# A change to a kernel

A Trainium2 kernel in Tile for eight cores. Each change is traced through the code before it is run; then its result is given, and at the end why.

## The inputs

From the reference program:

~~~python
kernel_name = 'mk_conv_preact_d1_conv_nhwc64_5c4015'
_drawn_inputs = setup_float32
def setup_float32(seed: int = 0):
    np.random.seed(seed)
    _w = jnp.asarray
    def _rec_inputs():
        import jax
        import jax.numpy as jnp
        _gk = jax.random.key(0)
        x = -0.0004039 + 1 * jax.random.normal(jax.random.fold_in(_gk, 1), (1, 512, 384, 64), jnp.float32)
        return x
    x = _rec_inputs()
    def _L0_conv_setup():
        import jax, jax.numpy as jnp
        import numpy as np
        INF = 1000000000.0
        EPS = 1e-05
        def layer_norm(x, g, b):
            mu = jnp.mean(x, axis=-1, keepdims=True)
            var = jnp.mean(jnp.square(x - mu), axis=-1, keepdims=True)
            return (x - mu) * jax.lax.rsqrt(var + EPS) * g + b
        key = jax.random.key(0)
        ks = jax.random.split(key, 12)
        B, S, N = (1, 512, 384)
        c_in, c_hid, c_z, H = (64, 32, 128, 8)
        d = c_hid * H
        sc = lambda fan: 1.0 / np.sqrt(fan)
        return {'m': jax.random.normal(ks[0], (B, S, N, c_in), jnp.float32), 'z': jax.random.normal(ks[1], (B, N, N, c_z), jnp.float32), 'mask': jnp.ones((B, N, N), jnp.float32), 'gamma_m': jnp.ones((c_in,), jnp.float32), 'beta_m': jnp.zeros((c_in,), jnp.float32), 'gamma_z': jnp.ones((c_z,), jnp.float32), 'beta_z': jnp.zeros((c_z,), jnp.float32), 'w_z': jax.random.normal(ks[2], (c_z, H), jnp.float32) * sc(c_z), 'b_z': jnp.zeros((H,), jnp.float32), 'w_v': jax.random.normal(ks[3], (c_in, d), jnp.float32) * sc(c_in), 'b_v': jnp.zeros((d,), jnp.float32), 'w_g': jax.random.normal(ks[4], (c_in, d), jnp.float32) * sc(c_in), 'b_g': jnp.zeros((d,), jnp.float32), 'w_o': jax.random.normal(ks[5], (d, c_in), jnp.float32) * sc(d), 'b_o': jnp.zeros((c_in,), jnp.float32)}
    _L0_conv_all = _L0_conv_setup()
    _L0_conv_in = {k: v for k, v in _L0_conv_all.items() if k in ('z', 'mask', 'gamma_m', 'beta_m', 'gamma_z', 'beta_z', 'w_z', 'b_z', 'w_v', 'b_v', 'w_g', 'b_g', 'w_o', 'b_o', )}
    del _L0_conv_all
    return {
        "x": x,
        "L0_conv_z": _L0_conv_in["z"],
        "L0_conv_mask": _L0_conv_in["mask"],
        "L0_conv_gamma_m": _L0_conv_in["gamma_m"],
        "L0_conv_beta_m": _L0_conv_in["beta_m"],
        "L0_conv_gamma_z": _L0_conv_in["gamma_z"],
        "L0_conv_beta_z": _L0_conv_in["beta_z"],
        "L0_conv_w_z": _L0_conv_in["w_z"],
        "L0_conv_b_z": _L0_conv_in["b_z"],
        "L0_conv_w_v": _L0_conv_in["w_v"],
        "L0_conv_b_v": _L0_conv_in["b_v"],
        "L0_conv_w_g": _L0_conv_in["w_g"],
        "L0_conv_b_g": _L0_conv_in["b_g"],
        "L0_conv_w_o": _L0_conv_in["w_o"],
        "L0_conv_b_o": _L0_conv_in["b_o"],
    }
def setup_float32(seed=0):
    import zlib
    import numpy as np
    out = dict(_drawn_inputs(seed))
    spreads = {'L0_conv_gamma_m': (1.0, 0.6),
     'L0_conv_beta_m': (0.0, 0.1),
     'L0_conv_gamma_z': (1.0, 0.6),
     'L0_conv_beta_z': (0.0, 2.0),
     'L0_conv_b_z': (0.0, 2.0),
     'L0_conv_b_v': (0.0, 0.1),
     'L0_conv_b_g': (0.0, 2.0),
     'L0_conv_b_o': (0.0, 0.1)}
    factors = {}
    for name, (base, spread) in spreads.items():
        noise = np.random.default_rng([zlib.crc32(name.encode()), seed]).standard_normal(out[name].shape)
        drawn = base * np.exp(spread * noise) if base else spread * noise
        out[name] = jnp.asarray(drawn.astype(out[name].dtype))
    for name, factor in factors.items():
        out[name] = (out[name] * factor).astype(out[name].dtype)
    return out
def setup_inputs():
    return {k: jnp.asarray(v).astype(jnp.bfloat16) for k, v in setup_float32(0).items()}
~~~

## The kernel

This version passes the check below. Lines that stand in the diff are not repeated here, as marked.

~~~python
from contextlib import ExitStack
import ml_dtypes
import numpy as np
from concourse import mybir
from concourse.libnrt import ArmIdentity
from concourse.replica_groups import get_dma_mask_from_physical
BF = mybir.dt.bfloat16
F32 = mybir.dt.float32
ET = mybir.EngineType
AF = mybir.ActivationFunctionType
OP = mybir.AluOpType
AX = mybir.AxisListType
S = 64
# ... lines 14 to 22 stand in the diff
    return {
        "x": (None, c, None, None),
        "L0_conv_z": (None, c, None, None),
        "L0_conv_mask": (None, c, None),
    }
def _arm_of_logical():
    return {a.logical: a for a in (ArmIdentity(k, n=128) for k in range(128))}
def kernel(tc, ins, outs):
    nc = tc.nc
    out = outs[0]
    x = ins["x"]
    z = ins["L0_conv_z"]
    mask = ins["L0_conv_mask"]
    arms = _arm_of_logical()
    P64 = np.eye(64) - 1.0 / 64
    P128 = np.eye(128) - 1.0 / 128
    idx = np.arange(128)
    grp = ((idx[:, None] % 64) // 2 == (idx[None, :] % 64) // 2) / 32.0
    pbd = np.kron(np.eye(2), P64)
    pdup = np.concatenate([np.concatenate([P64, P64], 1)] * 2, 0)
    cf = np.concatenate([P128, grp, pbd, pdup], 1).astype(np.float32)
    hot = np.zeros((128, 2, 32))
    for par in range(2):
        for uh in range(2):
            hot[64 * uh:64 * uh + 64, par, 2 * par + uh] = 1.0 / 64
    onesz = np.zeros((128, 4, 32))
    for s_ in range(4):
        onesz[:, s_, 8 * s_:8 * s_ + 8] = 1.0 / 128
    spread = np.zeros((128, 2, 2, 128))
    for hf in range(2):
        for mi2 in range(2):
            for uh in range(2):
                for par in range(2):
                    spread[64 * hf + 32 * mi2 + 2 * par + uh, mi2, uh, 64 * par:64 * par + 64] = 1.0
    sel = np.zeros((128, 3, 4, 4, 8))
    for g_ in range(3):
        for sub in range(4):
            for t_ in range(4):
                sel[16 * g_ + 4 * sub + t_, g_, t_, sub, :] = 1.0
    cb = np.concatenate([a.reshape(128, -1) for a in (hot, onesz, spread, sel)], 1).astype(ml_dtypes.bfloat16)
    cf_t = nc.inline_tensor(cf, name="tab_f32")
    cb_t = nc.inline_tensor(cb, name="tab_bf16")
    with ExitStack() as st:
        cp = st.enter_context(tc.sbuf_pool(name="consts", bufs=1))
# ... lines 67 to 76 stand in the diff
            return vp.tile([128, 3072], BF, tag="v", name=name)
        def col(name):
            return ins["L0_conv_" + name][:].rearrange("(p o) -> p o", o=1)
        nc.scalar.preload_act_table_set("natural_log_exp_and_others")
        identt = cp.tile([128, 128], BF, name="ident")
        nc.gpsimd.memset(identt[:], 0.0)
        nc.gpsimd.affine_select(out=identt[:], in_=identt[:], compare_op=OP.not_equal, fill=1.0, base=0,
                                pattern=[[-1, 128]], channel_multiplier=1)
        ident = identt[:]
        XC = 8
        xa = []
        for i in range(S // XC):
            t = big.tile([96, XC * 256], BF, tag=f"xa{i}", name="xa")
            nc.sync.dma_start(out=t[:].rearrange("p (s f) -> p s f", s=XC),
                              in_=x[0, i * XC:(i + 1) * XC].rearrange("s (p j) c -> p s (j c)", j=4))
            xa.append(t[:].rearrange("p (s j c) -> p s j c", s=XC, j=4))
        vecs = cp.tile([128, 9], BF, name="vecs")
        wz = cp.tile([128, 8], BF, name="wz")
        wvg = cp.tile([64, 512], BF, name="wvg")
        wo = cp.tile([128, 2, 64], BF, name="wo")
        bo = cp.tile([128, 64], BF, name="bo")
        mk = cp.tile([48, N], BF, name="mk")
        cfs = cp.tile([128, 512], F32, name="cfs")
        cbs = cp.tile([128, cb.shape[1]], BF, name="cbs")
        nc.sync.dma_start(out=wz[:], in_=ins["L0_conv_w_z"][:, :])
        nc.sync.dma_start(out=cfs[:], in_=cf_t[:, :])
        nc.sync.dma_start(out=cbs[:], in_=cb_t[:, :])
        nc.sync.dma_start(out=wvg[:, 0:256], in_=ins["L0_conv_w_v"][:, :])
        nc.sync.dma_start(out=wvg[:, 256:512], in_=ins["L0_conv_w_g"][:, :])
        nc.gpsimd.dma_start(out=vecs[:, 2:3], in_=col("gamma_z"))
        nc.gpsimd.dma_start(out=vecs[0:64, 0:1], in_=col("gamma_m"))
        nc.gpsimd.dma_start(out=vecs[0:64, 1:2], in_=col("beta_m"))
        nc.gpsimd.dma_start(out=vecs[:, 3:4], in_=col("beta_z"))
        nc.gpsimd.dma_start(out=vecs[:, 8:9], in_=ins["L0_conv_b_z"][:].rearrange("(o h e) -> o h e", o=1, e=1).to_broadcast([16, 8, 1]))
        nc.gpsimd.dma_start(out=vecs[:, 4:6], in_=ins["L0_conv_b_v"][:].rearrange("(g p) -> p g", g=2))
        nc.gpsimd.dma_start(out=vecs[:, 6:8], in_=ins["L0_conv_b_g"][:].rearrange("(g p) -> p g", g=2))
        p128 = cfs[:, 0:128]
        grpm = cfs[:, 128:256]
        pbdm = cfs[:, 256:384]
        pdupm = cfs[:, 384:512]
        hots = cbs[:, 0:64].rearrange("p (s m) -> p s m", s=2)
        onesz_s = cbs[:, 64:192].rearrange("p (s m) -> p s m", s=4)
# ... lines 119 to 140 stand in the diff
            for uu in range(4):
                for j in range(4):
                    for par in range(2):
                        o_ = (uu % 2) * 384 + j * 96
                        nc.tensor.transpose(pt[64 * par:64 * par + 64, uu // 2, o_:o_ + 96], xa[u4][:, 2 * uu + par, j, :], ident[0:96, 0:96])
            u0 = u4 * 4
            nc.scalar.copy(out=xT[:, u0:u0 + 2, :].rearrange("p u (n j) -> p u j n", j=4),
# ... lines 148 to 289 stand in the diff
                xc = bank2("xc")
                for uh in range(2):
                    for par in range(2):
                        nc.tensor.matmul(xc[64 * uh:64 * uh + 64, par, 0:N], w1[64 * par:64 * par + 64, :],
                                         xT[64 * par:64 * par + 64, 2 * m + uh, :], start=True, stop=True)
# ... lines 295 to 308 stand in the diff
            bc = bank2("bc")
            for uh in range(2):
# ... lines 311 to 354 stand in the diff
            s0 = sum(CHUNKS[:ch])
            for arm in tc.SwitchCoreId([ET.Pool, ET.SP], n=128):
                r = arm.logical % 8
# ... lines 358 to 411 stand in the diff
                    for hg in range(2):
                        nc.tensor.matmul(po[:, par * 192 + j * 64:par * 192 + j * 64 + 64],
                                         og[:, hg, par, :].rearrange("p (n j) -> p j n", j=3)[:, j, :],
# ... lines 415 to 426 stand in the diff
~~~

## The check

Each version is built for the chip and then run in the instruction-level simulator with its race detector on. The run must end, and the outputs must be finite and agree with the reference within bounds. A version can fail by a data race, a semaphore race, a deadlock, NaN or inf, wrong values, a read of memory that it has not written, or a refusal by the build. The simulator fills memory that was never written with NaN and refuses most reads of bytes that still belong to an earlier tile. Tile gives a tile its slot at its first write; tiles of one tag take their slots in the order in which the code first writes them, while other ready work may be reordered; a deadlock over slots is found when the kernel is built. The race detector takes semaphore waits and drains, with what follows from them, as order. Queue order serves between TensorE's matmuls and transposes, except in the row-tile case below; on another engine it does not order a compute instruction's write after an earlier compute instruction's read, whatever the distance. It also counts as data races, when nothing orders them, two engines on one PSUM bank and 32-partition quadrant, reads included; two matmuls from different row tiles of one tiling mode into one bank and quadrant; and two Pool instructions in which different Q7 cores both read or both write the same 16 partitions, the cores being counted from each operand's start partition. A wait on an engine's compute instruction covers its earlier compute instructions. Most reads of SBUF or PSUM bytes last written under another tensor's name are refused, padding included.

## Change 1, to the kernel above

~~~diff
--- before.py
+++ after.py
@@ -14,9 +14,9 @@
 N = 384
 NQ = 48
 H = 8
-CHUNKS = [8] * 7 + [4, 4]
-VBUFS = 9
-LOOKAHEAD = 8
+CHUNKS = [8] * 7 + [4, 2, 2]
+VBUFS = 7
+LOOKAHEAD = 4
 NOSYNC = mybir.DependencyInfo(mybir.DependencyClass.NoSync, mybir.DependencyReason.DATA)
 def input_shard_spec():
     c = ("core_a", "core_b", "hbm")
@@ -67,10 +67,14 @@
         big = st.enter_context(tc.sbuf_pool(name="big", bufs=1))
         vp = st.enter_context(tc.sbuf_pool(name="vp", bufs=VBUFS))
         lp = st.enter_context(tc.sbuf_pool(name="lp", bufs=2))
-        psA = st.enter_context(tc.psum_pool(name="psA", bufs=4))
         psB = st.enter_context(tc.psum_pool(name="psB", bufs=2))
+        ps0 = ExitStack()
+        psC = ps0.enter_context(tc.psum_pool(name="psC", bufs=3))
+        psM = ps0.enter_context(tc.psum_pool(name="psM", bufs=1))
         def bank(name, dt=F32, w=512):
-            return psA.tile([128, w], dt, tag="a1", name=name)
+            return psM.tile([128, w], dt, tag="m1", name=name)
+        def accbank(name):
+            return psC.tile([128, 512], F32, tag="acc", name=name)
         def bank2(name, dt=F32, w=512):
             return psB.tile([128, 2, w], dt, tag="b2", name=name)
         def vtile(name):
@@ -119,22 +123,24 @@
         spreads = cbs[:, 192:704].rearrange("p (a u m) -> p a u m", a=2, u=2)
         sels = cbs[:, 704:1088].rearrange("p (g m) -> p g m", g=3)
         stats_all = cp.tile([128, 8, 2], F32, name="stats_all")
-        w_all = big.tile([128, 8, 3, H, NQ], BF, name="w_all")
+        w_all = big.tile([128, 3, 8, 3, H, 16], BF, name="w_all")
         stag = [nc.dram_tensor(f"stag{i}", [8, sc, 128, 192], BF, kind="Internal") for i, sc in enumerate(CHUNKS)]
         cc = st.enter_context(tc.collective(
             replica_groups=[list(range(8))],
-            shared_outs=[stats_all[:], w_all[:]] + [t[:] for t in stag],
-            sems=2 + len(CHUNKS)))
+            shared_outs=[stats_all[:]] + [w_all[:, g_] for g_ in range(3)] + [t[:] for t in stag],
+            sems=4 + len(CHUNKS)))
         zts = [vtile("zt") for _ in range(6)]
         def zload(c8):
             nc.sync.dma_start(out=zts[c8][:].rearrange("p (q f) -> p q f", q=8),
                               in_=z[0, c8 * 8:c8 * 8 + 8].rearrange("q (p j) c -> p q (j c)", j=3))
-        for c8 in range(3):
+        nc.sync.dma_start(out=mk[:], in_=mask[0])
+        for c8 in range(6):
             zload(c8)
-        nc.sync.dma_start(out=mk[:], in_=mask[0])
+        st.enter_context(tc.manual_schedule(engines={ET.PE, ET.Activation, ET.DVE}))
         xT = big.tile([128, 32, N], BF, name="xT")
-        bst = cp.tile([128, 24, 6], F32, name="bst")
-        acc = cp.tile([128, 2, 8], F32, name="acc")
+        bst = cp.tile([128, 28, 6], F32, name="bst")
+        acc = cp.tile([128, 2, 4], F32, name="acc")
+        nbn = 0
         junk = cp.tile([128, N], BF, name="junk")
         for u4 in range(8):
             pt = bank2("xt", BF, 1024)
@@ -148,142 +154,97 @@
                            in_=pt[:, 0, 0:768].rearrange("p (u j n) -> p u j n", u=2, j=4))
             nc.scalar.copy(out=xT[:, u0 + 2, :].rearrange("p (n j) -> p j n", j=4),
                            in_=pt[:, 1, 0:384].rearrange("p (j n) -> p j n", j=4))
-            nc.scalar.activation(out=xT[:, u0 + 3, :].rearrange("p (n j) -> p j n", j=4),
-                                 in_=pt[:, 1, 384:768].rearrange("p (j n) -> p j n", j=4), func=AF.Copy, accum_out=acc[:, 0, u4:u4 + 1])
-            nc.scalar.activation(out=junk[:], in_=pt[:, 1, 384:768], func=AF.Square, accum_out=acc[:, 1, u4:u4 + 1])
-            for uu in range(3):
-                lastbn = nc.vector.bn_stats(out=bst[:, u4 * 3 + uu, :], in_=xT[:, u0 + uu, :])
+            dst = xT[:, u0 + 3, :].rearrange("p (n j) -> p j n", j=4)
+            src = pt[:, 1, 384:768].rearrange("p (j n) -> p j n", j=4)
+            if u4 % 2:
+                nc.scalar.activation(out=dst, in_=src, func=AF.Copy, accum_out=acc[:, 0, u4 // 2:u4 // 2 + 1])
+                nc.scalar.activation(out=junk[:], in_=pt[:, 1, 384:768], func=AF.Square, accum_out=acc[:, 1, u4 // 2:u4 // 2 + 1])
+            else:
+                nc.scalar.copy(out=dst, in_=src)
+            for uu in range(4 - u4 % 2):
+                nc.vector.bn_stats(out=bst[:, nbn, :], in_=xT[:, u0 + uu, :])
+                nbn += 1
         mv = cp.tile([128, 4], F32, name="mv")
         nc.vector.bn_aggr(out=mv[:, 0:2], in_=bst[:].rearrange("p a b -> p (a b)"))
         nc.vector.scalar_tensor_tensor(out=mv[:, 1:2], in0=mv[:, 0:1], scalar=mv[:, 0:1], in1=mv[:, 1:2], op0=OP.mult, op1=OP.add)
         nc.vector.tensor_reduce(out=mv[:, 2:4], in_=acc[:], axis=AX.X, op=OP.add)
         nc.vector.tensor_scalar(out=mv[:, 2:4], in0=mv[:, 2:4], scalar1=1.0 / (32 * N), scalar2=None, op0=OP.mult)
         mine = cp.tile([128, 2], F32, name="mine")
-        imine = nc.vector.scalar_tensor_tensor(out=mine[:], in0=mv[:, 0:2], scalar=0.75, in1=mv[:, 2:4], op0=OP.mult, op1=OP.add)
+        nc.vector.scalar_tensor_tensor(out=mine[:], in0=mv[:, 0:2], scalar=28.0 / 32, in1=mv[:, 2:4], op0=OP.mult, op1=OP.add)
         i1 = cc.remote_dma_broadcast_einops(stats_all[:], mine[:], remote_sem=cc.sems[0], repeat="R p f -> S p R f")
         cc.wait_inc(cc.sems[0], i1, acquire=[stats_all[:]])
-        for c8 in range(3, 6):
-            nc.gpsimd.tensor_copy(out=zts[c8][0:1, 0:1], in_=mine[0:1, 0:1])
-            zload(c8)
         nc.gpsimd.dma_start(out=wo[:], in_=ins["L0_conv_w_o"][:, :].rearrange("(g p) c -> p g c", g=2))
         nc.gpsimd.dma_start(out=bo[:], in_=ins["L0_conv_b_o"][:].rearrange("(o c) -> o c", o=1).to_broadcast([128, 64]))
-        setup = ExitStack()
-        setup.enter_context(tc.issue_after(imine.ins))
         eps = cp.tile([128, 1], F32, name="eps")
         nc.vector.memset(eps[:], 1e-5)
         vf = cp.tile([128, 9], F32, name="vf")
         gwz = cp.tile([128, 8], F32, name="gwz")
         nc.vector.tensor_copy(out=vf[:, 2:3], in_=vecs[:, 2:3])
         nc.vector.tensor_scalar(out=gwz[:], in0=wz[:], scalar1=vf[:, 2:3], scalar2=None, op0=OP.mult)
-        pwz = bank2("pwz")[:, 0, :]
+        pwz = bank("pwz")
         nc.tensor.matmul(pwz[:, 0:8], p128, gwz[:], start=True, stop=True)
         wzp = cp.tile([128, 4, 32], BF, name="wzp")
         nc.gpsimd.memset(wzp[:], 0.0)
         for s_ in range(4):
             nc.vector.tensor_copy(out=wzp[:, s_, 8 * s_:8 * s_ + 8], in_=pwz[:, 0:8])
-        lnexp = []
-        mt = cp.tile([128, 3, N], F32, name="mt")
-        wmine = cp.tile([128, 3, H, NQ], BF, name="wmine")
-        zst = ExitStack()
-        zp = zst.enter_context(tc.sbuf_pool(name="zp", bufs=2))
-        zs = zst.enter_context(tc.sbuf_pool(name="zs", bufs=1))
-        lgs = []
-        def zgroup(g_):
-            pl, pm, pe = bank("pl"), bank("pm"), bank("pe")
-            for c4 in range(4):
-                zt = zts[2 * g_ + c4 // 2][:].rearrange("p (q j c) -> p q j c", q=8, j=3)
-                pz = bank2("pz", BF, 1024)
-                for q_ in range(4):
-                    for j in range(3):
-                        o_ = (q_ % 2) * 384 + j * 128
-                        nc.tensor.transpose(pz[:, q_ // 2, o_:o_ + 128], zt[:, (c4 % 2) * 4 + q_, j, :], ident)
-                zT = zp.tile([128, 4, N], BF, name="zT")
-                sq = zp.tile([128, 4, N], BF, name="sqz")
-                nc.vector.tensor_copy(out=zT[:].rearrange("p (a b) n -> p a (b n)", a=2), in_=pz[:, :, 0:768])
-                if c4 == 1:
-                    nc.gpsimd.tensor_tensor(out=sq[:], in0=zT[:], in1=zT[:], op=OP.mult)
-                else:
-                    nc.scalar.activation(out=sq[:], in_=zT[:], func=AF.Square)
-                for (pp, lhs, rhs) in ((pl, wzp, zT), (pm, onesz_s, zT), (pe, onesz_s, sq)):
-                    for t_ in range(4):
-                        nc.tensor.matmul(pp[32 * t_:32 * t_ + 32, 0:N], lhs[:, c4, :], rhs[:, t_, :], start=(c4 == 0), stop=(c4 == 3))
-            m2 = zs.tile([128, N], F32, name="m2")
-            nc.scalar.activation(out=m2[:], in_=pm[:, 0:N], func=AF.Square)
-            va = zs.tile([128, N], F32, name="va")
-            nc.vector.tensor_tensor(out=va[:], in0=pe[:, 0:N], in1=m2[:], op=OP.subtract)
-            sdz = zs.tile([128, N], F32, name="sdz")
-            nc.scalar.activation(out=sdz[:], in_=va[:], func=AF.Ln, bias=eps[:])
-            rz = zs.tile([128, N], F32, name="rz")
-            nc.scalar.activation(out=rz[:], in_=sdz[:], func=AF.Exp, scale=-0.5)
-            lg = zs.tile([128, N], F32, name="lg")
-            lg2 = zs.tile([128, N], F32, tag=f"lg2{g_}", name="lg2")
-            nmx = zs.tile([128, 1], F32, tag=f"nmx{g_}", name="nmx")
-            nc.vector.tensor_tensor(out=lg[:], in0=pl[:, 0:N], in1=rz[:], op=OP.mult)
-            nc.vector.scalar_tensor_tensor(out=lg2[:], in0=lg[:], scalar=bz[:], in1=mt[:, g_, :], op0=OP.add, op1=OP.add)
-            nc.vector.tensor_reduce(out=nmx[:], in_=lg2[:], axis=AX.X, op=OP.max, negate=True)
-            ex = zs.tile([128, N], F32, name="ex")
-            sm = zs.tile([128, 1], F32, name="sm")
-            lnexp.append(nc.scalar.activation(out=ex[:], in_=lg2[:], func=AF.Exp, bias=nmx[:], accum_out=sm[:]))
-            rs = zs.tile([128, 1], F32, name="rs")
-            nc.vector.reciprocal(out=rs[:], in_=sm[:])
-            wn = zs.tile([128, N], BF, name="wn")
-            nc.vector.tensor_scalar(out=wn[:].rearrange("p (n j) -> p j n", j=3), in0=ex[:].rearrange("p (j n) -> p j n", j=3), scalar1=rs[:], scalar2=None, op0=OP.mult)
-            pw = bank2("pw", BF, 1024)[:, 0, :]
-            for kt in range(3):
-                nc.tensor.transpose(pw[:, kt * 128:kt * 128 + 128], wn[:, kt * 128:kt * 128 + 128], ident)
-            for kt in range(3):
-                nc.vector.tensor_copy(
-                    out=wmine[:, kt, :, g_ * 16:g_ * 16 + 16].rearrange("p h (s t) -> p t s h", t=4),
-                    in_=pw[:, kt * 128:kt * 128 + 128].rearrange("p (t s h) -> p t s h", t=4, s=4))
         wzr = cp.tile([128, 16, 8], BF, name="wzr")
         nc.gpsimd.tensor_copy(out=wzr[:], in_=wz[:].rearrange("p (o h) -> p o h", o=1).to_broadcast([128, 16, 8]))
-        pbz = bank2("pbz")[:, 0, :]
+        pbz = bank("pbz")
         nc.tensor.matmul(pbz[:, 0:1], wzr[:].rearrange("p t h -> p (t h)"), vecs[:, 3:4], start=True, stop=True)
         bz = cp.tile([128, 1], F32, name="bz")
         nc.vector.tensor_tensor(out=bz[:], in0=pbz[:, 0:1], in1=vecs[:, 8:9], op=OP.add)
-        for g_ in range(3):
-            pmk = bank2("pmk")[:, 0, :]
-            nc.tensor.matmul(pmk[:, 0:N], sels[0:48, g_, :], mk[:].rearrange("p (n j) -> p j n", j=3), start=True, stop=True)
-            nc.vector.tensor_scalar(out=mt[:, g_, :], in0=pmk[:, 0:N], scalar1=-1.0, scalar2=1e9, op0=OP.add, op1=OP.mult)
-        zgroup(0)
+        mt = cp.tile([128, 3, N], F32, name="mt")
         gwm = cp.tile([64, 512], F32, name="gwm")
-        nc.vector.tensor_copy(out=vf[0:64, 0:1], in_=vecs[0:64, 0:1])
-        nc.vector.tensor_scalar(out=gwm[:], in0=wvg[:], scalar1=vf[0:64, 0:1], scalar2=None, op0=OP.mult)
-        pwc = bank2("pwc")[:, 0, :]
-        nc.tensor.matmul(pwc[:, :], pdupm[0:64, :], gwm[:], start=True, stop=True)
         wc = cp.tile([128, 512], F32, name="wc")
-        nc.vector.tensor_copy(out=wc[:], in_=pwc[:])
-        pb0 = bank2("pb0")[:, 0, :]
-        for b_ in range(4):
-            nc.tensor.matmul(pb0[:, b_:b_ + 1], wvg[:, 128 * b_:128 * b_ + 128], vecs[0:64, 1:2], start=True, stop=True)
         b0 = cp.tile([128, 4], F32, name="b0")
-        nc.vector.tensor_tensor(out=b0[:], in0=pb0[:, 0:4], in1=vecs[:, 4:8], op=OP.add)
-        setup.close()
+        def setup2():
+            for g_ in range(3):
+                pmk = bank("pmk")
+                nc.tensor.matmul(pmk[:, 0:N], sels[0:48, g_, :], mk[:].rearrange("p (n j) -> p j n", j=3), start=True, stop=True)
+                nc.vector.tensor_scalar(out=mt[:, g_, :], in0=pmk[:, 0:N], scalar1=-1.0, scalar2=1e9, op0=OP.add, op1=OP.mult)
+                yield
+            nc.vector.tensor_copy(out=vf[0:64, 0:1], in_=vecs[0:64, 0:1])
+            nc.vector.tensor_scalar(out=gwm[:], in0=wvg[:], scalar1=vf[0:64, 0:1], scalar2=None, op0=OP.mult)
+            yield
+            pwc = bank("pwc")
+            nc.tensor.matmul(pwc[:, :], pdupm[0:64, :], gwm[:], start=True, stop=True)
+            nc.vector.tensor_copy(out=wc[:], in_=pwc[:])
+            yield
+            pb0 = bank("pb0")
+            for b_ in range(4):
+                nc.tensor.matmul(pb0[:, b_:b_ + 1], wvg[:, 128 * b_:128 * b_ + 128], vecs[0:64, 1:2], start=True, stop=True)
+            nc.vector.tensor_tensor(out=b0[:], in0=pb0[:, 0:4], in1=vecs[:, 4:8], op=OP.add)
+            yield
         ssum = cp.tile([128, 2], F32, name="ssum")
-        nc.vector.tensor_reduce(out=ssum[:], in_=stats_all[:].rearrange("p r f -> p f r"), axis=AX.X, op=OP.add)
-        pg = bank2("pg")[:, 0, :]
-        nc.tensor.matmul(pg[:, 0:2], grpm, ssum[:], start=True, stop=True)
         gst = cp.tile([128, 6], F32, name="gst")
-        nc.vector.tensor_copy(out=gst[:, 0:2], in_=pg[:, 0:2])
-        nc.vector.tensor_scalar(out=gst[:, 2:3], in0=gst[:, 0:1], scalar1=-1.0, scalar2=None, op0=OP.mult)
-        nc.vector.scalar_tensor_tensor(out=gst[:, 3:4], in0=gst[:, 2:3], scalar=gst[:, 0:1], in1=gst[:, 1:2], op0=OP.mult, op1=OP.add)
         gsd = cp.tile([128, 1], F32, name="gsd")
-        nc.scalar.activation(out=gsd[:], in_=gst[:, 3:4], func=AF.Ln, bias=eps[:])
-        nc.scalar.activation(out=gst[:, 4:5], in_=gsd[:], func=AF.Exp, scale=-0.5)
-        nc.vector.tensor_tensor(out=gst[:, 5:6], in0=gst[:, 2:3], in1=gst[:, 4:5], op=OP.mult)
+        w1 = cp.tile([128, 64], BF, name="w1")
+        bvec = cp.tile([128, 1], F32, name="bvec")
+        weff = cp.tile([128, 512], BF, name="weff")
         negm, rgn = gst[:, 2:3], gst[:, 4:5]
-        w1 = cp.tile([128, 64], BF, name="w1")
-        nc.vector.tensor_scalar(out=w1[:], in0=pdupm[:, 0:64], scalar1=rgn, scalar2=None, op0=OP.mult)
-        pbs = bank2("pbs")[:, 0, :]
-        nc.tensor.matmul(pbs[:, 0:1], pbdm, gst[:, 5:6], start=True, stop=True)
-        bvec = cp.tile([128, 1], F32, name="bvec")
-        nc.vector.tensor_copy(out=bvec[:], in_=pbs[:, 0:1])
-        weff = cp.tile([128, 512], BF, name="weff")
-        nc.vector.tensor_scalar(out=weff[:], in0=wc[:], scalar1=rgn, scalar2=None, op0=OP.mult)
+        def gnstat():
+            nc.vector.tensor_reduce(out=ssum[:], in_=stats_all[:].rearrange("p r f -> p f r"), axis=AX.X, op=OP.add)
+            pg = bank("pg")
+            nc.tensor.matmul(pg[:, 0:2], grpm, ssum[:], start=True, stop=True)
+            yield
+            nc.vector.tensor_copy(out=gst[:, 0:2], in_=pg[:, 0:2])
+            nc.vector.tensor_scalar(out=gst[:, 2:3], in0=gst[:, 0:1], scalar1=-1.0, scalar2=None, op0=OP.mult)
+            nc.vector.scalar_tensor_tensor(out=gst[:, 3:4], in0=gst[:, 2:3], scalar=gst[:, 0:1], in1=gst[:, 1:2], op0=OP.mult, op1=OP.add)
+            nc.scalar.activation(out=gsd[:], in_=gst[:, 3:4], func=AF.Ln, bias=eps[:])
+            yield
+            nc.scalar.activation(out=gst[:, 4:5], in_=gsd[:], func=AF.Exp, scale=-0.5)
+            nc.vector.tensor_tensor(out=gst[:, 5:6], in0=gst[:, 2:3], in1=gst[:, 4:5], op=OP.mult)
+            nc.vector.tensor_scalar(out=w1[:], in0=pdupm[:, 0:64], scalar1=rgn, scalar2=None, op0=OP.mult)
+            yield
+            pbs = bank("pbs")
+            nc.tensor.matmul(pbs[:, 0:1], pbdm, gst[:, 5:6], start=True, stop=True)
+            nc.vector.tensor_copy(out=bvec[:], in_=pbs[:, 0:1])
+            yield
+            nc.vector.tensor_scalar(out=weff[:], in0=wc[:], scalar1=rgn, scalar2=None, op0=OP.mult)
+            yield
         vq = {}
-        rstds = []
+        rstds = [lp.tile([128, N], BF, tag=f"rstd{mg}", bufs=1, name="rstd") for mg in range(4)]
         def lnvar(mg):
-            va = bank("va")
             sqs = []
             for mi in range(4):
                 m = 4 * mg + mi
@@ -295,14 +256,17 @@
                 sq = lp.tile([128, 2, N], BF, name="sq", bufs=8)
                 nc.scalar.activation(out=sq[:], in_=xc[:, :, 0:N], func=AF.Square, bias=bvec[:])
                 sqs.append(sq)
+                yield
+            va = bank("va")
             for par in range(2):
                 for mi in range(4):
                     nc.tensor.matmul(va[32 * mi:32 * mi + 32, 0:N], hots[:, par, :], sqs[mi][:, par, :], start=(par == 0), stop=(par == 1))
             lnv = lp.tile([128, N], F32, name="lnv")
+            yield
             nc.scalar.activation(out=lnv[:], in_=va[:, 0:N], func=AF.Ln, bias=eps[:])
-            rstd = lp.tile([128, N], BF, tag=f"rstd{mg}", bufs=1, name="rstd")
-            lnexp.append(nc.scalar.activation(out=rstd[:], in_=lnv[:], func=AF.Exp, scale=-0.5))
-            rstds.append(rstd)
+            yield
+            nc.scalar.activation(out=rstds[mg][:], in_=lnv[:], func=AF.Exp, scale=-0.5)
+            yield
         def lnmul(m):
             mg, mi = m // 4, m % 4
             hf = 64 * (mi // 2)
@@ -311,44 +275,149 @@
                 nc.tensor.matmul(bc[:, uh, 0:N], spreads[hf:hf + 64, mi % 2, uh, :], rstds[mg][hf:hf + 64, :], start=True, stop=True)
             xs = xT[:, 2 * m:2 * m + 2, :]
             nc.vector.scalar_tensor_tensor(out=xs, in0=xs, scalar=negm, in1=bc[:, :, 0:N], op0=OP.add, op1=OP.mult)
-        def v_proj(m):
-            lnmul(m)
-            vt = vtile("v")
-            v = vt[:].rearrange("p (b i d) -> p b i d", b=2, i=6)
-            for half in range(3):
-                pv = bank2("pv")
-                for a in range(2):
-                    i = half * 2 + a
-                    uh, kt = i // 3, i % 3
-                    for par in range(2):
-                        nc.tensor.matmul(pv[:, par, a * 256:a * 256 + 256],
-                                         xT[64 * par:64 * par + 64, 2 * m + uh, kt * 128:kt * 128 + 128],
-                                         weff[64 * par:64 * par + 64, 0:256], start=True, stop=True)
-                src = pv[:]
-                dst = v[:, :, half * 2:half * 2 + 2, :].rearrange("p b a d -> p b (a d)")
-                if half == 2 and m % 2 == 0:
-                    nc.vector.tensor_copy(out=dst, in_=src)
-                else:
-                    nc.scalar.copy(out=dst, in_=src)
-            vq[m] = v
-        zgroup(1)
-        zgroup(2)
+        def v_part(m, half, on_dve):
+            if half == 0:
+                vq[m] = vtile("v")[:].rearrange("p (b i d) -> p b i d", b=2, i=6)
+            v = vq[m]
+            pv = bank2("pv")
+            for a in range(2):
+                i = half * 2 + a
+                uh, kt = i // 3, i % 3
+                for par in range(2):
+                    nc.tensor.matmul(pv[:, par, a * 256:a * 256 + 256],
+                                     xT[64 * par:64 * par + 64, 2 * m + uh, kt * 128:kt * 128 + 128],
+                                     weff[64 * par:64 * par + 64, 0:256], start=True, stop=True)
+            dst = v[:, :, half * 2:half * 2 + 2, :].rearrange("p b a d -> p b (a d)")
+            if on_dve:
+                nc.vector.tensor_copy(out=dst, in_=pv[:])
+            else:
+                nc.scalar.copy(out=dst, in_=pv[:])
+        def vunits(m):
+            return [lambda: lnmul(m)] + [lambda h_=h_: v_part(m, h_, False) for h_ in range(3)]
+        wmine = [cp.tile([128, 3, H, 16], BF, name=f"wmine{g_}") for g_ in range(3)]
+        zst = ExitStack()
+        zp = zst.enter_context(tc.sbuf_pool(name="zp", bufs=3))
+        zs = zst.enter_context(tc.sbuf_pool(name="zs", bufs=2))
+        zTs, sqz, accs = {}, {}, {}
+        def ztrans(c):
+            zt = zts[c // 2][:].rearrange("p (q j c) -> p q j c", q=8, j=3)
+            pz = bank2("pz", BF, 1024)
+            for q_ in range(4):
+                for j in range(3):
+                    o_ = (q_ % 2) * 384 + j * 128
+                    nc.tensor.transpose(pz[:, q_ // 2, o_:o_ + 128], zt[:, (c % 2) * 4 + q_, j, :], ident)
+            zTs[c] = zp.tile([128, 4, N], BF, name="zT")
+            nc.vector.tensor_copy(out=zTs[c][:].rearrange("p (a b) n -> p a (b n)", a=2), in_=pz[:, :, 0:768])
+        def zsquare(c):
+            sqz[c] = zp.tile([128, 4, N], BF, name="sqz", bufs=4)
+            if c in (1, 4, 7):
+                nc.gpsimd.tensor_tensor(out=sqz[c][:], in0=zTs[c][:], in1=zTs[c][:], op=OP.mult)
+            else:
+                nc.scalar.activation(out=sqz[c][:], in_=zTs[c][:], func=AF.Square)
+        def zmm(which, c):
+            g_, c4 = c // 4, c % 4
+            if c4 == 0:
+                accs[which, g_] = accbank("z" + which)
+            lhs, rhs = {"l": (wzp, zTs), "m": (onesz_s, zTs), "e": (onesz_s, sqz)}[which]
+            for t_ in range(4):
+                nc.tensor.matmul(accs[which, g_][32 * t_:32 * t_ + 32, 0:N], lhs[:, c4, :], rhs[c][:, t_, :], start=(c4 == 0), stop=(c4 == 3))
+        lgt = {}
+        def soft_a(g_):
+            pl, pm, pe = accs["l", g_], accs["m", g_], accs["e", g_]
+            m2 = zs.tile([128, N], F32, name="m2")
+            nc.scalar.activation(out=m2[:], in_=pm[:, 0:N], func=AF.Square)
+            yield
+            va = zs.tile([128, N], F32, name="zva")
+            nc.vector.tensor_tensor(out=va[:], in0=pe[:, 0:N], in1=m2[:], op=OP.subtract)
+            yield
+            sdz = zs.tile([128, N], F32, tag="m2", name="sdz")
+            nc.scalar.activation(out=sdz[:], in_=va[:], func=AF.Ln, bias=eps[:])
+            yield
+            rz = zs.tile([128, N], F32, tag="zva", name="rz")
+            nc.scalar.activation(out=rz[:], in_=sdz[:], func=AF.Exp, scale=-0.5)
+            yield
+            lgt[g_] = zs.tile([128, N], F32, name="lg")
+            nc.vector.tensor_tensor(out=lgt[g_][:], in0=pl[:, 0:N], in1=rz[:], op=OP.mult)
+        def soft_b(g_):
+            lg2 = zs.tile([128, N], F32, name="lg2")
+            nmx = zs.tile([128, 1], F32, name="nmx")
+            nc.vector.scalar_tensor_tensor(out=lg2[:], in0=lgt[g_][:], scalar=bz[:], in1=mt[:, g_, :], op0=OP.add, op1=OP.add)
+            yield
+            nc.vector.tensor_reduce(out=nmx[:], in_=lg2[:], axis=AX.X, op=OP.max, negate=True)
+            yield
+            ex = zs.tile([128, N], F32, tag="lg", name="ex")
+            sm = zs.tile([128, 1], F32, name="sm")
+            nc.scalar.activation(out=ex[:], in_=lg2[:], func=AF.Exp, bias=nmx[:], accum_out=sm[:])
+            yield
+            rs = zs.tile([128, 1], F32, name="rs")
+            nc.vector.reciprocal(out=rs[:], in_=sm[:])
+            wn = zs.tile([128, N], BF, name="wn")
+            nc.vector.tensor_scalar(out=wn[:].rearrange("p (n j) -> p j n", j=3), in0=ex[:].rearrange("p (j n) -> p j n", j=3), scalar1=rs[:], scalar2=None, op0=OP.mult)
+            yield
+            pw = bank("pw", BF, 1024)
+            for kt in range(3):
+                nc.tensor.transpose(pw[:, kt * 128:kt * 128 + 128], wn[:, kt * 128:kt * 128 + 128], ident)
+            yield
+            for kt in range(3):
+                nc.vector.tensor_copy(
+                    out=wmine[g_][:, kt].rearrange("p h (s t) -> p t s h", t=4),
+                    in_=pw[:, kt * 128:kt * 128 + 128].rearrange("p (t s h) -> p t s h", t=4, s=4))
+            n_ = cc.remote_dma_broadcast_einops(
+                w_all[:, g_].rearrange("p r a b c -> p r (a b c)"), wmine[g_][:].rearrange("p a b c -> p (a b c)"),
+                remote_sem=cc.sems[1 + g_], repeat="R p f -> S p R f")
+            cc.wait_inc(cc.sems[1 + g_], n_, acquire=[w_all[:, g_]])
+            yield
+        threads = []
+        def tick():
+            for t_ in threads[:2]:
+                if next(t_, 0) == 0:
+                    threads.remove(t_)
+        def ln_thread():
+            yield from gnstat()
+            for mg in range(4):
+                yield from lnvar(mg)
+        threads.append(setup2())
+        ztrans(0)
+        zsquare(0)
+        ztrans(1)
+        zsquare(1)
+        lnt = ln_thread()
+        for c in range(12):
+            g_ = c // 4
+            if c == 7:
+                threads.append(lnt)
+            if c + 2 < 12:
+                ztrans(c + 2)
+                zsquare(c + 2)
+                tick()
+            zmm("l", c)
+            zmm("m", c)
+            tick()
+            if c > 0 and c % 4:
+                zmm("e", c - 1)
+            tick()
+            if c % 4 == 3:
+                zmm("e", c)
+                for _ in soft_a(g_):
+                    tick()
+                threads.insert(0, soft_b(g_))
+        while threads:
+            tick()
         zst.close()
-        i2 = cc.remote_dma_broadcast_einops(
-            w_all[:].rearrange("p r a b c -> p r (a b c)"), wmine[:].rearrange("p a b c -> p (a b c)"),
-            remote_sem=cc.sems[1], repeat="R p f -> S p R f")
-        cc.wait_inc(cc.sems[1], i2, acquire=[w_all[:]])
-        for mg in range(4):
-            lnvar(mg)
+        ps0.close()
         x2 = []
         for i in range(S // XC):
             t = big.tile([128, XC * 192], BF, tag=f"xa{i}", name="x2")
-            nc.gpsimd.tensor_copy(out=t[0:1, 0:1], in_=w_all[0:1, 0, 0, 0, 0:1])
+            nc.gpsimd.tensor_copy(out=t[0:1, 0:1], in_=w_all[0:1, 2, 0, 0, 0, 0:1])
             nc.sync.dma_start(out=t[:].rearrange("p (s f) -> p s f", s=XC),
                               in_=x[0, i * XC:(i + 1) * XC].rearrange("s (p j) c -> p s (j c)", j=3))
             x2.append(t[:].rearrange("p (s f) -> p s f", s=XC))
+        psA = st.enter_context(tc.psum_pool(name="psA", bufs=4))
+        def bank(name):
+            return psA.tile([128, 512], F32, tag="a1", name=name)
         for m in range(LOOKAHEAD):
-            v_proj(m)
+            for u_ in vunits(m):
+                u_()
         ap = st.enter_context(tc.sbuf_pool(name="ap", bufs=2))
         def send(ch, ost):
             sc = CHUNKS[ch]
@@ -358,54 +427,55 @@
                 root = arms[arm.logical - r]
                 if r != 0:
                     cc.remote_dma(stag[ch][r].rearrange("s p f -> p s f"), ost[:],
-                                  remote_sem=cc.sems[2 + ch], pid=root.pa.pnc, routing_id=root.pa.rid,
+                                  remote_sem=cc.sems[4 + ch], pid=root.pa.pnc, routing_id=root.pa.rid,
                                   dma_engine_mask=get_dma_mask_from_physical(arm.pa.phys, root.pa.phys))
                 else:
                     cc.wait_entry_barrier(synchronizes=[stag[ch][:]])
                     n = sum(get_dma_mask_from_physical(arms[arm.logical + k].pa.phys, arm.pa.phys).bit_count() for k in range(1, 8))
                     nc.sync.dma_start(out=out[0, s0:s0 + sc].rearrange("s (p j) c -> p s (j c)", p=128), in_=ost[:])
-                    cc.wait_inc(cc.sems[2 + ch], n, acquire=[stag[ch][:]])
+                    cc.wait_inc(cc.sems[4 + ch], n, acquire=[stag[ch][:]])
                     for k in range(1, 8):
                         nc.sync.dma_start(
                             out=out[0, k * S + s0:k * S + s0 + sc].rearrange("s q c -> (s q c)").rearrange("(a b) -> a b", a=128),
                             in_=stag[ch][k].rearrange("s p f -> (s p f)").rearrange("(a b) -> a b", a=128))
-        ch, left, ost, pending = 0, CHUNKS[0], None, []
-        for pr in range(32):
-            if pr % 2 == 0 and pr // 2 + LOOKAHEAD < 16:
-                v_proj(pr // 2 + LOOKAHEAD)
+        gts, ogs = {}, {}
+        state = {"ch": 0, "left": CHUNKS[0], "ost": None}
+        pending = []
+        def gate(pr, hg):
+            if pr >= 32:
+                return
+            if hg == 0:
+                gts[pr] = ap.tile([128, 2, 2, N], BF, name="g", bufs=3)
+            pgt = bank2("pgt")
+            for par in range(2):
+                nc.tensor.matmul(pgt[:, par, 0:N], weff[64 * par:64 * par + 64, 256 + 128 * hg:384 + 128 * hg],
+                                 xT[64 * par:64 * par + 64, pr, :], start=True, stop=True)
+            nc.scalar.activation(out=gts[pr][:, hg], in_=pgt[:, :, 0:N], func=AF.Sigmoid, bias=b0[:, 2 + hg:3 + hg])
+        def attend(pr, par, hg):
             m, uh = pr // 2, pr % 2
-            v = vq[m]
-            g = ap.tile([128, 2, 2, N], BF, name="g")
-            for hg in range(2):
-                pgt = bank2("pgt")
-                for par in range(2):
-                    nc.tensor.matmul(pgt[:, par, 0:N], weff[64 * par:64 * par + 64, 256 + 128 * hg:384 + 128 * hg],
-                                     xT[64 * par:64 * par + 64, pr, :], start=True, stop=True)
-                sig = nc.scalar.activation(out=g[:, hg], in_=pgt[:, :, 0:N], func=AF.Sigmoid, bias=b0[:, 2 + hg:3 + hg])
-                for prev in (lnexp if lnexp else [last]):
-                    tc.add_manual_dep(sig.ins, prev.ins.name, NOSYNC, reason="one activation table switch")
-                lnexp.clear()
-                last = sig
-            og = ap.tile([128, 2, 2, N], BF, name="og")
-            for par in range(2):
-                for hg in range(2):
-                    pa = bank("pa")
-                    for kt in range(3):
-                        for hl in range(4):
-                            h = hg * 4 + hl
-                            nc.tensor.matmul(pa[32 * hl:32 * hl + 32, 0:N].rearrange("p (r q) -> p r q", r=8),
-                                             v[:, par, uh * 3 + kt, 32 * h:32 * h + 32],
-                                             w_all[:, :, kt, h, :], start=(kt == 0), stop=(kt == 2))
-                    nc.vector.scalar_tensor_tensor(out=og[:, hg, par, :], in0=pa[:, 0:N], scalar=b0[:, hg:hg + 1],
-                                                   in1=g[:, hg, par, :], op0=OP.add, op1=OP.mult)
+            if par == 0 and hg == 0:
+                ogs[pr] = ap.tile([128, 2, 2, N], BF, name="og")
+            pa = bank("pa")
+            for kt in range(3):
+                for hl in range(4):
+                    h = hg * 4 + hl
+                    nc.tensor.matmul(pa[32 * hl:32 * hl + 32, 0:N].rearrange("p (r g q) -> p r g q", r=8, g=3),
+                                     vq[m][:, par, uh * 3 + kt, 32 * h:32 * h + 32],
+                                     w_all[:, :, :, kt, h, :].rearrange("p g r q -> p r g q"), start=(kt == 0), stop=(kt == 2))
+            nc.vector.scalar_tensor_tensor(out=ogs[pr][:, hg, par, :], in0=pa[:, 0:N], scalar=b0[:, hg:hg + 1],
+                                           in1=gts[pr][:, hg, par, :], op0=OP.add, op1=OP.mult)
+        def project(pr):
+            ch, left = state["ch"], state["left"]
             if left == CHUNKS[ch]:
-                ost = ap.tile([128, CHUNKS[ch], 192], BF, name="ost", bufs=3)
+                state["ost"] = ap.tile([128, CHUNKS[ch], 192], BF, name="ost", bufs=3)
+            ost = state["ost"]
             s_in = CHUNKS[ch] - left
             x2b = ap.tile([128, 2, 192], BF, name="x2b")
             s0 = 2 * pr
             nc.gpsimd.tensor_tensor(out=x2b[:].rearrange("p s (j c) -> p (s j) c", c=64),
                                     in0=x2[s0 // XC][:, s0 % XC:s0 % XC + 2, :].rearrange("p s (j c) -> p (s j) c", c=64),
                                     in1=bo[:].rearrange("p (o c) -> p o c", o=1).to_broadcast([128, 6, 64]), op=OP.add)
+            og = ogs.pop(pr)
             po = bank("po")
             for par in range(2):
                 for j in range(3):
@@ -415,12 +485,27 @@
                                          wo[:, hg, :], start=(hg == 0), stop=(hg == 1))
             nc.vector.tensor_tensor(out=ost[:, s_in:s_in + 2, :].rearrange("p s f -> p (s f)"), in0=po[:, 0:384],
                                     in1=x2b[:].rearrange("p s f -> p (s f)"), op=OP.add)
-            left -= 2
+            state["left"] = left - 2
             if pending:
                 send(*pending.pop())
-            if left == 0:
+            if state["left"] == 0:
                 pending.append((ch, ost))
-                ch += 1
-                left = CHUNKS[ch] if ch < len(CHUNKS) else 0
+                state["ch"] = ch + 1
+                state["left"] = CHUNKS[ch + 1] if ch + 1 < len(CHUNKS) else 0
+        gate(0, 0)
+        gate(0, 1)
+        extra = []
+        for pr in range(32):
+            if pr % 2 == 0 and pr // 2 + LOOKAHEAD < 16:
+                extra += vunits(pr // 2 + LOOKAHEAD)
+            for par in range(2):
+                gate(pr + 1, par)
+                if extra:
+                    extra.pop(0)()
+                attend(pr, par, 0)
+                attend(pr, par, 1)
+                if par == 0 and pr > 0:
+                    project(pr - 1)
+        project(31)
         for p_ in pending:
             send(*p_)
~~~

### Trace

1. The diff, hunk by hunk.
- Constants: `CHUNKS` becomes seven 8s, 4, 2, 2; `VBUFS` 7; `LOOKAHEAD` 4.
- Pools: psB (2 x 2 banks) comes first, then psC (3, tag `acc`) and psM (1, tag `m1`) on `ps0`.
- `w_all` becomes [128, 3, 8, 3, H, 16], shared as three slices; semaphores become `4 + len(CHUNKS)`. All six z loads are early.
- `manual_schedule` fixes the order of PE, Activation and DVE. Statistics: `bst` 28 entries, `acc` 4.
- Part of the setup (`setup2`), `soft_b` of the z groups, and `gnstat` and `lnvar` become generators stepped by `tick()`; `wmine` splits in three.
- After `ps0.close()`, psA (4 banks) opens and `bank` is redefined.
- The main loop splits into `gate`, `attend`, `project` and `vunits`.

2. Counts. 56 + 4 + 2 + 2 = 64 rows. Semaphore 0 serves the statistics, 1 to 3 the weight groups, and 4 to 13 the ten chunks; 14 are requested. No index is shared by two uses.

3. PSUM space. psB takes 4 banks, psC 3, psM 1, total 8. `bank("pw", BF, 1024)` is 2 KiB, one bank. Later psB 4 plus psA 4 is again 8, and `ps0.close()` comes before psA opens. `bank` is looked up at call time, and `while threads: tick()` exhausts every generator before the redefinition.

4. Statistics. Even `u4` gives 4 bn entries and odd gives 3: 4·4 + 4·3 = 28, so `bst` is full. `acc` columns `u4 // 2` for 1, 3, 5, 7 are 0 to 3, all written. Four activation columns over `1.0 / (32 * N)` plus 28/32 of the bn mean is the mean over 32 columns. Correct weighting.

5. Does the one psM slot deadlock under a fixed engine order? A danger exists: were `pw` held while another generator issued a matmul and its DVE read, PE would wait on copies standing behind that read on DVE. The ticks must be run by hand.
- c=0: setup2 steps 1, 2, 3 (`pmk`). c=1: `gwm`, `pwc`, `pb0`. c=2: setup2 ends. Each allocates and reads in one step.
- c=3: soft_a(0) runs with no threads; soft_b(0) is inserted. c=4: lg2, nmx, ex. c=5: wn, `pw` transposes, copies. c=6: ends. Nothing else uses psM meanwhile.

6. c=7 appends `lnt`. Its three ticks are `pg` matmul, gst copy and Ln, then w1. The four ticks in soft_a(1) are `pbs`, weff, and two `xc` steps. Between the `pg` matmul and its copy only `zmm("l", 7)` and `zmm("m", 7)` are issued, in other banks.
- c=8, soft_b(1) with lnvar(0): (lg2, xc2), (nmx, xc3), (ex, `va` matmuls). c=9: (wn, Ln of `va`), (`pw` transposes, Exp), (`pw` copies, next xc).
- So `va` is read one tick before `pw` is written, and no bank is requested between `pw` and its copies.

7. The last group. c=10: soft_b(1) ends as lnvar(1) does xc1, then xc2. c=11: xc3, then `va` matmuls. soft_a(2)'s four ticks: Ln, Exp, and two xc of lnvar(2). Then (lg2, xc), (nmx, xc), (ex, `va`), (wn, Ln), (`pw`, Exp), (copies, xc). The pattern repeats without an overlap, and afterwards lnvar runs alone. The cycle suspected in step 5 does not occur.

8. `acc` slots. Group 1 first writes `zl` at c=4; all three group 0 tiles were last read in soft_a(0) at c=3. Group 2 at c=8 follows soft_a(1) at c=7. The first-write order l, m, e holds each time.

9. z buffers. At iteration c, zT(c+2) needs zT(c-1)'s slot, whose matmuls were issued in iteration c-1. sqz(c+2) needs sqz(c-2)'s: for c=5, sqz3, read by `zmm("e", 3)` at c=3; for c=6, sqz4, read at c=5. Three and four slots suffice. In `zs`, soft_b(1) has ended before soft_a(2) writes, so the shared `lg`, `m2` and `zva` tags rotate behind finished readers.

10. v slots. Six z tiles plus v0 fill seven. v1 to v6 reuse z slots, all transposed by c=9. v7 needs v0, finished at pr=1, while v7 starts at pr=6. Two pops per pr drain four units per two pr, so v(m) is ready at pr = 2m-7, ahead of `attend` at 2m. `gate(pr + 1)` reads xT columns that `lnmul` has already rewritten; `gate(0)` follows m=0 to 3.

11. Other main-loop slots. `og` has two: og(pr) needs og(pr-2), consumed by `project(pr - 2)` in iteration pr-1. `g` has three, with pr and pr+1 live. `pa` and `po` are each read directly after their matmuls. `send` still trails one project, and the final loop sends chunk 9.

12. Weight layout. `wmine[g_]` is [128, 3, H, 16], broadcast into contiguous 3072-element slices with rank outside. The moving view `p g r q -> p r g q` gives column r·48 + g·16 + q, the former NQ order, 384 columns. Each slice has its own wait with acquire before `attend`. Every lane writes its own slice, so readers see no unwritten bytes.

13. Engines and banks. DVE never takes two PSUM inputs: `pe` with SBUF m2, `pl` with SBUF rz. Pool squares only SBUF. Row tiles `par` write separate banks in `xc`, `pv` and `pgt`, which answers the Trainium skill's warning on row tiles in one bank. The four `zmm` outputs sit in separate quadrants, so each start flag clears only its own, as the skill's PSUM page describes the zero region.

14. Cross-core waits. The w0 wait on other cores depends on group 0 and on engine work issued before it; the only Pool square near it, c=7, feeds nothing that w0's senders need. No ring across cores appears.

15. Space: `vp` drops by 12 KiB, while zp grows about 9 KiB and `g` 3 KiB; nothing approaches the limit.

16. Weighing: no fault was found. The riskiest access is `pw` in the single psM slot beside `lnvar`, closed by the tick alignment in which `nc.scalar.activation(out=lnv[:], in_=va[:, 0:N], func=AF.Ln, bias=eps[:])` is issued a tick earlier. The handling of slice-wise shared outputs by the builder remains unprinted. The forecast is a pass.

Verdict before the run: it passes the check (chance of passing: 80 in 100).

### Result

The version passed the check.

## Why change 1 passed

A near version failed with a semaphore race:

~~~text
concourse.bass_interp.WorkerRaceCondition: Worker process crashed during simulation: 1 (exit code 1)
Worker 1 raised bass_rust.SemaphoreRace: core 2 (I-1856) increments semaphore 103:collective_2_88 from 16 to 32 and is ordered neither after PE (I-25154)'s wait for it >= 16 nor after core 0 (I-1016) (incremented it to 2), core 6 (I-1016) (incremented it to 4), core 4 (I-1016) (incremented it to 6), core 5 (I-1016) (incremented it to 8), core 3 (I-1016) (incremented it to 10), core 2 (I-1016) (incremented it to 12), core 1 (I-1016) (incremented it to 14), core 7 (I-1016) (incremented it to 16), which that wait counted: on hardware it may land first and be what that wait saw instead.
~~~

From that version to this one:

~~~diff
--- before.py
+++ after.py
@@ -428,5 +428,5 @@
                 if r != 0:
                     cc.remote_dma(stag[ch][r].rearrange("s p f -> p s f"), ost[:],
-                                  remote_sem=cc.sems[2 + ch], pid=root.pa.pnc, routing_id=root.pa.rid,
+                                  remote_sem=cc.sems[4 + ch], pid=root.pa.pnc, routing_id=root.pa.rid,
                                   dma_engine_mask=get_dma_mask_from_physical(arm.pa.phys, root.pa.phys))
                 else:
@@ -434,5 +434,5 @@
                     n = sum(get_dma_mask_from_physical(arms[arm.logical + k].pa.phys, arm.pa.phys).bit_count() for k in range(1, 8))
                     nc.sync.dma_start(out=out[0, s0:s0 + sc].rearrange("s (p j) c -> p s (j c)", p=128), in_=ost[:])
-                    cc.wait_inc(cc.sems[2 + ch], n, acquire=[stag[ch][:]])
+                    cc.wait_inc(cc.sems[4 + ch], n, acquire=[stag[ch][:]])
                     for k in range(1, 8):
                         nc.sync.dma_start(
~~~

One place that could break, and in the near version did, was the semaphore index. The change replaces one weight broadcast on `cc.sems[1]` by three, with `remote_sem=cc.sems[1 + g_]`, so indices 1, 2 and 3 are taken. `send` must then start at 4. `cc.sems[4 + ch]` gives 4 to 13 for ten chunks, and `sems=4 + len(CHUNKS)` provides 14.

The near version kept `cc.sems[2 + ch]` in `send`: chunk 0 shared index 2 with weight group 1, and chunk 1 shared index 3 with group 2. Its message fits index 2. Eight cores each add 2, the broadcast total of 16, for which PE waits, likely `attend` reading `w_all` on the root: `cc.wait_inc` itself holds no engine, and the later reader of its `acquire=` buffer carries the wait. Core 2 then adds 16 more, likely its chunk 0 `cc.remote_dma`.

Core 2 may send once its own weights have arrived, which says nothing about arrivals at the root. The chunk's 16 could therefore satisfy the weight wait early. The deciding rule is the message's: an increment that a wait did not count must be ordered after that wait or after the increments it counted. With one index per use, no chunk increment can meet a weight wait.

On a chip. No chip run of this version is shown, and a pass in the simulator leaves that open.

The trace in hindsight. Step 2 decided it: "No index is shared by two uses", recounted as 0, 1 to 3 and 4 to 13, which is 14. The close of step 15, "nothing approaches the limit", is false: by the printed tiles about 189 KiB per partition is taken while `zp` and `zs` are open, of the about 208 KiB that the Trainium skill's SBUF page calls usable, so the limit is near though not passed. The tick alignment of steps 5 to 7, the 28 entries of step 4 and the 12, 9 and 3 KiB of step 15 recount correctly.

Step 16 ranks `pw` in the single psM slot as the riskiest access; the near version's run shows that the semaphore index was a real risk too, which step 16 does not name. The pass settles, for the build and simulator, the doubt of step 16 about slice-wise shared outputs, and the slot-deadlock question of step 5. Step 14's cross-core argument is brief and leans on the declared waits; the pass supports it.

To carry over. When a change splits one collective into several with their own semaphores, list every index expression over its full range, in remote sends and in their `wait_inc` calls, and check that no two uses meet, not only that the total is large enough.
